# A change to a kernel

A Trainium2 kernel in raw Bass. Each change is traced through the code before it is run; then its result is given, and at the end why.

## The inputs

From the reference program:

~~~python
kernel_name = 'mk_gnn_preln_d2_gnn_r8_dc8ca7'
~~~

The reference program's inputs, by name, type and shape:

~~~text
x: float32 [1250, 768]
src: int32 [20000]
dst: int32 [20000]
edge_type_34: int32 [20000]
L0_gnn_W1: float32 [1024, 768]
L0_gnn_att_src1: float32 [8, 128]
L0_gnn_att_dst1: float32 [8, 128]
L0_gnn_b1: float32 [1024]
L0_gnn_W2: float32 [768, 1024]
L0_gnn_att_src2: float32 [1, 768]
L0_gnn_att_dst2: float32 [1, 768]
L0_gnn_b2: float32 [768]
L1_gnn_W_rel: float32 [34, 768, 768]
L1_gnn_W_root: float32 [768, 768]
L1_gnn_b_rgcn: float32 [768]
L1_gnn_W_gcn: float32 [768, 768]
L1_gnn_b_gcn: float32 [768]
~~~

## The kernel

This version passes the check below. Parts that the changes do not touch are left out, as marked.

~~~python
import concourse.bass as bass
from concourse import mybir
from contextlib import ExitStack
P = 128
NODES = 1250
DIM = 768
EDGES = 20000
HEADS, HEAD_DIM = 8, 128
RELATIONS = 34
NEG_SLOPE = 0.2
SOFTMAX_EPS = 1e-16
LN_EPS = 1e-5
NEGATIVE = -1e30
BIG = 3e38
NT = -(-NODES // P)
LAST = NODES - (NT - 1) * P
NP = NT * P
# ... lines 18 to 22 left out
REL_TILES = (EDGES - RELATIONS) // P + 1 + RELATIONS
# ... lines 24 to 26 left out
GT = 4
GROUPS = (EDGES - NT) // (GT * P) + 1 + NT
GROUPS += -GROUPS % 4
DST_TILES = GROUPS * GT
F_SRC, F_DLOC, F_REL, F_DREL, FIELDS = 0, 1, 2, 3, 4
TABLE_COLS = -(-REL_TILES // P)
CC = NP + RELATIONS
def gnn_kernel(nc, x, src, dst, etype, W1, as1, ad1, b1, W2, as2, ad2, b2,
               Wrel, Wroot, brg, Wgcn, bgcn, out):
    f32, bf16, i32, i16 = mybir.dt.float32, mybir.dt.bfloat16, mybir.dt.int32, mybir.dt.int16
    f32r = mybir.dt.float32r
    ALU, ACT, AX = mybir.AluOpType, mybir.ActivationFunctionType, mybir.AxisListType
    ds = bass.ds
# ... lines 40 to 57 left out
    with top:
# ... lines 59 to 62 left out
        def sem(name):
            return top.enter_context(nc.semaphore(name))
        keep = holder(top)
        PS = top.enter_context(nc.psum_tensor("PS", [P, 8, 512], f32))
        PSf = PS[:, :, :].rearrange("p b n -> p (b n)")
        def banks(b, n):
            return PSf[:, b * 512:b * 512 + n]
        iota = keep("iota", [P, P])
        iota16 = keep("iota16", [P, NP], i16)
        pidx = keep("pidx", [P, 1])
        ident = keep("ident", [P, P])
        tri = keep("tri", [P, P])
        ones = keep("ones", [P, P])
        eps_ln = keep("eps_ln", [P, 1])
        region_x = keep("region_x", [P, NT * DIM])
        region_h = keep("region_h", [P, NT * HEADS * HCOLS])
        dinv = keep("dinv", [P, NT])
        etab = keep("etab", [P, DST_TILES, FIELDS])
        rtab = keep("rtab", [P, REL_ROOM])
        pair_tile = keep("pair_tile", [P, NT, RELATIONS], bf16)
        pair_place = keep("pair_place", [P, NT, RELATIONS], bf16)
        rel_base = keep("rel_base", [1, RELATIONS], i32)
        slot_flat = keep("slot_flat", [P, DST_TILES])
        slot_of = keep("slot_of", [P, DST_TILES], i32)
        tile_rel = keep("tile_rel", [1, REL_TILES], i32)
        next_rel = keep("next_rel", [1, REL_TILES], i32)
# ... lines 89 to 94 stand in the diff
        uv2 = keep("uv2", [P, 2, NT])
        x_sb = region_x[:, :].rearrange("p (j i) -> p j i", i=DIM)
        x2 = x_sb
# ... lines 98 to 100 left out
        acc = region_h[:, 0:NT * DIM].rearrange("p (j c) -> p j c", c=DIM)
        s_chain, links = sem("dve_chain"), [0]
        def chain(dve):
            def link(ins):
                links[0] += 1
                ins.then_inc(s_chain, 1)
                dve.wait_ge(s_chain, links[0])
# ... lines 108 to 116 left out
        def scatter_all(pool, table, rows, slots, stage_row, stage_idx, done, staged):
            def send(c, half):
                nc.gpsimd.tensor_copy(stage_row[:EP, half, :, :], rows[:EP, ds(c * SB, SB), :])
                nc.gpsimd.tensor_copy(stage_idx[:EP, half, :], slots[:EP, ds(c * SB, SB)]).then_inc(staged, 1)
                pool.wait_ge(staged, c + 1)
                pool.sem_inc(s_go, 1)
# ... lines 123 to 127 left out
            with pool.Fori(1, EC // SB // 2) as i:
                for half in range(2):
                    pool.wait_ge(done[half], i * (16 * SB))
                    pool.sem_inc(s_go, 1)
# ... lines 132 to 134 left out
        def walk_columns(pool, groups, issue, collect, done):
            for half in range(2):
                issue(half, half)
            with pool.Fori(1, GROUPS // 4) as i:
                with pool.If(i * 4 < groups):
                    for half in range(2):
                        pool.wait_ge(done[half], i * (16 * SB))
                        pool.sem_inc(s_go, 1)
                        collect(i * 2 + (half - 2), half)
                        issue(i * 2 + half, half)
            steps = pool.snap((groups + 3) // 4)
            for half in range(2):
                pool.wait_ge(done[half], steps * (16 * SB))
                pool.sem_inc(s_go, 1)
# ... lines 149 to 156 left out
        def project_pe(pe, pj, source, input_ready, xT, rhs, beside=None):
# ... lines 158 to 167 left out
            for j in range(NT):
# ... lines 169 to 173 left out
                for k in range(pj.k):
                    at = 0
                    for w in pj.widths:
                        last = nc.tensor.matmul(banks(2 + 3 * (j % 2), 1536)[:, at:at + w],
                                                xT[:, j % 2, k, :], rhs[:, k, at:at + w],
                                                start=(k == 0), stop=(k == pj.k - 1))
                        at += w
                last.then_inc(pj.multiplied, 1)
                if beside is not None:
                    beside(j)
        def project_act(act, pj, xT, move=None):
            for j in range(NT):
# ... lines 186 to 188 left out
                if move is None:
# ... lines 190 to 208 left out
        def split_project_pe(pe, pj, source, input_ready, xhi, xlo, whi, wlo):
# ... lines 210 to 218 left out
            for j in range(NT):
# ... lines 220 to 224 left out
                for k in range(pj.k):
                    for n, (x_, w_) in enumerate(((xhi, whi), (xhi, wlo), (xlo, whi))):
                        at = 0
                        for w in pj.widths:
                            last = nc.tensor.matmul(banks(2 + 3 * (j % 2), 1536)[:, at:at + w],
                                                    x_[:, j % 2, k, :], w_[:, k, at:at + w],
                                                    start=(k == 0 and n == 0), stop=(k == pj.k - 1 and n == 2))
                            at += w
# ... lines 233 to 243 left out
        with ExitStack() as st:
# ... lines 245 to 264 left out
            with ExitStack() as st2:
                sb2 = holder(st2)
                ids = sb2("ids", [P, 3, EC], i32)
                cut = sb2("cut", [P, 2, EC], i32)
                keyd = sb2("keyd", [P, EC])
                keyx = sb2("keyx", [P, EC])
                edge0 = sb2("edge0", [P, 3], i32)
# ... lines 272 to 276 left out
                tot = sb2("tot", [P, NT])
                tiles = sb2("tiles", [P, NT])
                tilesi = sb2("tilesi", [P, NT], i32)
# ... lines 280 to 285 stand in the diff
                stage_idx = sb2("stage_idx", [P, 2, SB], i32)
                with nc.Block() as block:
                    @block.sync
# ... lines 289 to 305 left out
                    def _(pool):
                        pool.memset(x_sb[:, NT - 1, :], 0.0).then_inc(s_pad, 1)
                        pool.iota(iota16[:, :], [[1, NP]], base=0, channel_multiplier=0).then_inc(s_const, 1)
                        pool.iota(iota[:, :], [[1, P]], base=0, channel_multiplier=0,
                                  allow_small_or_imprecise_dtypes=True).then_inc(s_const, 1)
                        pool.iota(pidx[:, :], [[1, 1]], base=0, channel_multiplier=1,
                                  allow_small_or_imprecise_dtypes=True).then_inc(s_const, 1)
                        pool.wait_ge(s_pad_rows, 1)
                        pool.dma_start(dst_table.rearrange("(p a) f -> p (a f)", p=P),
                                       blank[:, :, :].rearrange("p a f -> p (a f)")).then_inc(s_tabs, 16)
                        pool.wait_ge(s_tabs, 16)
                        pool.wait_ge(s_pos, 1)
                        scatter_all(pool, dst_table, fields, pos_dst, stage_row, stage_idx, s_scat, s_stage)
# ... lines 319 to 339 left out
                    def _(dve):
# ... lines 341 to 346 left out
                        v.tensor_scalar(tri[:, :], iota[:, 0:P], pidx[:, :], None, ALU.is_gt)
                        v.tensor_scalar(ident[:, :], iota[:, 0:P], pidx[:, :], None, ALU.is_equal).then_inc(s_const, 1)
                        dve.wait_ge(s_ids, 96)
                        v.tensor_single_scalar(cut[:EP, 0, :], ids[:EP, 1, :], 7, ALU.arith_shift_right)
                        link(v.tensor_single_scalar(cut[:EP, 1, :], ids[:EP, 1, :], P - 1, ALU.bitwise_and))
# ... lines 352 to 365 left out
                        def places(key, nb, unit_shift, pos):
                            h, r = hot[:EP, 0:nb, :], run[:EP, 0:nb, :]
                            link(v.tensor_tensor(h, key[:EP, :].unsqueeze(1).to_broadcast([EP, nb, EC]),
                                                 iota[:EP, 0:nb].unsqueeze(2).to_broadcast([EP, nb, EC]), ALU.is_equal))
# ... lines 370 to 382 left out
                            link(v.scalar_tensor_tensor(off[:EP, 0:nb], base[:EP, 0:nb], float(2 ** unit_shift),
                                                        banks(b, 64)[:EP, 0:nb], ALU.mult, ALU.add))
                            link(v.scalar_tensor_tensor(off[:EP, 0:nb], off[:EP, 0:nb], -1.0, before[:EP, 0:nb],
                                                        ALU.add, ALU.subtract))
                            link(v.tensor_tensor(r, r, off[:EP, 0:nb].unsqueeze(2).to_broadcast([EP, nb, EC]), ALU.add))
# ... lines 388 to 390 left out
                        def group_of(units, nb, result):
                            c = cmps[:, :, :]
                            link(v.tensor_tensor(c, base[0:1, 0:nb].unsqueeze(1).to_broadcast([1, units, nb]),
                                                 iota[0:1, 0:units].unsqueeze(2).to_broadcast([1, units, nb]), ALU.is_le))
                            link(v.tensor_reduce(cmpr[0:1, 0:units], c, AX.X, ALU.add))
                            link(v.tensor_scalar(cmpr[0:1, 0:units], cmpr[0:1, 0:units], -1.0, None, ALU.add))
                            link(v.tensor_copy(result, cmpr[0:1, 0:units]))
                        places(keyd, NT, 9, pos_dst[:EP, :])
                        v.tensor_single_scalar(cut[:EP, 0, :], pos_dst[:EP, :], 7, ALU.arith_shift_right)
                        link(v.tensor_single_scalar(cut[:EP, 1, :], pos_dst[:EP, :], P - 1, ALU.bitwise_and))
                        v.tensor_copy(keyd[:EP, :], cut[:EP, 0, :])
                        link(v.tensor_copy(keyx[:EP, :], cut[:EP, 1, :]))
                        link(v.scalar_tensor_tensor(keyx[:EP, :], keyx[:EP, :], float(DST_TILES), keyd[:EP, :], ALU.mult, ALU.add))
# ... lines 404 to 410 stand in the diff
                                last = v.bn_stats(stats[:, j, c, :], x_sb[:, j, c * 384:(c + 1) * 384])
                        link(last)
                        for j in range(NT):
# ... lines 414 to 454 left out
        with ExitStack() as st:
            sb = holder(st)
            C = sb("C", [P, NT, CC])
            with ExitStack() as st2:
                sb2 = holder(st2)
                hot_src = sb2("hot_src", [P, GT, CC], bf16)
# ... lines 461 to 467 stand in the diff
                n_rel = sb2("n_rel", [P, RELATIONS])
                rtiles = sb2("rtiles", [P, RELATIONS])
                rtilesi = sb2("rtilesi", [P, RELATIONS], i32)
                rbase = sb2("rbase", [P, RELATIONS])
                pairi = region_x[:, NT * NP // 2:NT * NP // 2 + 2 * NT * RELATIONS].bitcast(i32).rearrange(
                    "p (o j r) -> p o j r", o=2, r=RELATIONS)
                started = sb2("started", [P, TABLE_COLS, RELATIONS])
                n_started = sb2("n_started", [P, TABLE_COLS])
# ... lines 476 to 483 stand in the diff
                    "pairs_counted", "pairs_present", "pairs_prefix", "rel_sizes_used", "slots_ready", "tile_rel_turned"))
                with nc.Block() as block:
                    @block.sync
                    def _(sp):
                        sp.dma_start(etab[:, :, :], dst_table.rearrange("(p t) f -> p t f", p=P)).then_inc(s_et, 16)
                        sp.wait_ge(s_inv, 1)
                        sp.dma_start(inv_count.rearrange("(j p r) o -> p j (r o)", p=P, r=RELATIONS), inv[:, :, :]).then_inc(s_moved, 16)
# ... lines 491 to 496 stand in the diff
                        nc.scalar.activation(deg[:, :], deg[:, :], ACT.Sqrt).then_inc(s_sqrt, 1)
                        for k in range(NT):
                            act.wait_ge(s_cT, k + 1)
                            nc.scalar.copy(CT[:, k, :], banks(3 * (k % 2), NP)).then_inc(s_cTe, 1)
                    @block.vector
                    def _(dve):
# ... lines 503 to 509 stand in the diff
                                               ALU.mult, ALU.add)
                        groups = dve.value_load(n_groups[0:1, 0:1], min_val=0, max_val=GROUPS)
                        with dve.Fori(0, GROUPS // 2) as i:
                            with dve.If(i * 2 < groups):
                                for u in range(2 * GT):
                                    t = i * (2 * GT) + u
                                    dve.wait_ge(s_used, t + 1)
                                    e = etab[:, ds(t, 1), :].rearrange("p o f -> p (o f)")
                                    v.tensor_scalar(hot_src[:, u % GT, 0:NP], iota16[:, :], e[:, F_SRC:F_SRC + 1], None, ALU.is_equal)
                                    v.tensor_scalar(hot_src[:, u % GT, NP:], iota16[:, 0:RELATIONS], e[:, F_REL:F_REL + 1], None, ALU.is_equal)
# ... lines 520 to 530 stand in the diff
                                        ALU.is_gt).then_inc(s_pres, 1)
                        link(v.tensor_scalar(inv[:, :, :], C[:, :, NP:], 1.0, None, ALU.max))
                        v.reciprocal(inv[:, :, :], inv[:, :, :]).then_inc(s_inv, 1)
                        link(v.tensor_reduce(deg[:, :], C[:, :, 0:NP], AX.X, ALU.add))
# ... lines 535 to 555 left out
                        link(v.tensor_single_scalar(pairi[:, 1, :, :], pairi[:, 0, :, :], P - 1, ALU.bitwise_and))
# ... lines 557 to 565 left out
                        for j in range(NT):
                            v.tensor_scalar(mask[:, j, :], C[:, j, 0:NP], 0.0, NEGATIVE, ALU.is_equal, ALU.mult)
# ... lines 568 to 573 left out
                        link(v.tensor_tensor(first[:, 1:], trel[:, 1:], trel[:, 0:REL_TILES - 1], ALU.not_equal))
                        link(v.scalar_tensor_tensor(first[:, :], trel[:, :], float(RELATIONS - 1), first[:, :], ALU.is_lt, ALU.mult))
                        link(v.scalar_tensor_tensor(first[:, :], trel[:, :], 1.0, first[:, :], ALU.add, ALU.mult))
                        v.tensor_copy(next_rel[:, :], first[:, :])
# ... lines 578 to 604 stand in the diff
                        nc.tensor.matmul(banks(6, NT * RELATIONS), ones[:, :], pflat, start=True, stop=True).then_inc(s_rpre, 1)
                        pe.wait_ge(s_counts, 1)
                        for k in range(NT):
                            if k >= 2:
                                pe.wait_ge(s_cTe, k - 1)
                            for j in range(NT):
                                last = nc.tensor.transpose(banks(3 * (k % 2), NP)[:, j * P:(j + 1) * P],
                                                           C[:, j, k * P:(k + 1) * P], ident[:, :])
# ... lines 613 to 619 left out
        with ExitStack() as st:
# ... lines 621 to 631 left out
            widx = sb("widx", [P, 2, SB], i32)
# ... lines 633 to 640 left out
            with nc.Block() as block:
                @block.sync
                def _(sp):
# ... lines 644 to 653 left out
                    def load(h, g):
                        sp.dma_start(rows_v[:, g, :], vr[ds(h, 1), 1, :].to_broadcast([P, NP])).then_inc(s_vm[g], 16)
                        sp.dma_start(rows_m[:, g, :], mr[ds(h, 1), :].to_broadcast([P, NP])).then_inc(s_vm[g], 16)
                    def store(h, g):
                        sp.wait_ge(s_hn, h + 3)
                        sp.sem_inc(s_go_sp, 1)
                        sp.dma_start(h1v[ds(h, 1), :, :, :].rearrange("o p j c -> (o p) j c"), hn[:, g, :, :]).then_inc(s_hd[g], 16)
                    for g in range(2):
                        load(g, g)
                    with sp.Fori(0, HEADS // 2 - 1) as i:
                        for g in range(2):
# ... lines 665 to 667 left out
                            sp.sem_inc(s_hfree, 1)
# ... lines 669 to 673 left out
                def _(pool):
                    def gather(c, half):
                        nc.gpsimd.tensor_copy(widx[:, half, :], slot_flat[:, ds(c * SB, SB)]).then_inc(s_ixs, 1)
                        pool.wait_ge(s_ixs, c + 1)
                        pool.sem_inc(s_go, 1)
# ... lines 679 to 681 left out
                    def keep_slots(c, half):
                        nc.gpsimd.tensor_copy(slot_of[:, ds(c * SB, SB)], got[:, half, :]).then_inc(s_kept, 1)
                        pool.wait_ge(s_kept, c + 3)
                        pool.sem_inc(s_go, 1)
                    groups = pool.value_load(n_groups[0:1, 0:1], min_val=1, max_val=GROUPS)
                    pool.sem_inc(s_kept, 2)
                    walk_columns(pool, groups, gather, keep_slots, s_sld)
                @block.scalar
                def _(act):
                    fill = msg_dram.rearrange("(t p) o -> t p o", p=P)
                    used = act.value_load(n_rel_tiles[0:1, 0:1], min_val=1, max_val=REL_TILES)
                    with act.Fori(0, REL_TILES // 2) as i:
                        with act.If(i * 2 >= used):
                            for u in range(2):
                                act.dma_start(fill[ds(i * 2 + u, 1), :, :].rearrange("o p n -> (o p) n"),
                                              region_h[:, 0:DIM]).then_inc(s_fill, 16)
                        with act.If(i * 2 < used):
                            act.sem_inc(s_fill, 32)
                    act.wait_ge(s_turned, 3)
                    nc.scalar.copy(m_sb[:, :], banks(0, P)[:80, :]).then_inc(s_rows, 1)
                    with act.Fori(0, HEADS // 2) as i:
                        for g in range(2):
                            h = i * 2 + g
                            act.wait_ge(s_vm[g], i * 32 + 32)
                            def leaky(k):
                                act.wait_ge(s_mm, h * NT + (k + 1))
                                nc.scalar.activation(tt[:, k % SLOTS, :], rows_v[:, g, :], ACT.Relu,
                                                     bias=u_pos[:, ds(h, 1), k:k + 1].rearrange("p o k -> p (o k)"),
# ... lines 710 to 718 left out
                def _(dve):
                    v = nc.vector
                    link = chain(dve)
                    for h in range(HEADS):
# ... lines 723 to 726 left out
                        dve.sem_inc(s_rowf, 1)
# ... lines 728 to 736 left out
                    with dve.Fori(0, HEADS // 2) as i:
                        for g in range(2):
# ... lines 739 to 743 left out
                            def shift(k):
                                dve.wait_ge(s_pre, h * NT + (k + 1))
                                v.scalar_tensor_tensor(tt[:, k % SLOTS, :], tt[:, k % SLOTS, :],
                                                       u_neg[:, ds(h, 1), k:k + 1].rearrange("p o k -> p (o k)"),
# ... lines 748 to 769 left out
                def _(pe):
                    pe.sem_inc(s_mm, SLOTS)
                    pe.sem_inc(s_hn, 2)
                    pe.sem_inc(s_hfree, 2)
# ... lines 774 to 776 left out
                    with pe.Fori(0, HEADS // 2) as i:
                        for g in range(2):
                            h = i * 2 + g
                            pe.wait_ge(s_hn, h + 1)
                            for k in range(NT):
                                pe.wait_ge(s_mul, h * NT + (k + 1))
                                for j in range(NT):
                                    last = nc.tensor.matmul(PS[:, 4 * g + j // 3, (j % 3) * HCOLS:(j % 3 + 1) * HCOLS],
                                                            tt[:, k % SLOTS, j * P:(j + 1) * P],
                                                            hA[:, k, ds(h, 1), :].rearrange("p o c -> p (o c)"),
                                                            start=(k == 0 and j % 3 == 0), stop=(k == NT - 1), skip_group_check=True)
                                last.then_inc(s_mm, 1)
        RQ = 4
        with ExitStack() as st:
# ... lines 791 to 809 left out
            with nc.Block() as block:
                @block.sync
                def _(sp):
                    sp.dma_start(w2[:, :, :], W2.rearrange("(k p) c -> p k c", p=P)).then_inc(s_w2, 16)
                    with nc.allow_non_contiguous_dma(reason="vectors as columns"):
                        sp.dma_start(att2[:, :, 0], as2.rearrange("o (k p) -> p (o k)", p=P)).then_inc(s_p2, 16)
                        sp.dma_start(att2[:, :, 1], ad2.rearrange("o (k p) -> p (o k)", p=P)).then_inc(s_p2, 16)
                        sp.dma_start(b1c[:, :], b1.rearrange("(k p) -> p k", p=P)).then_inc(s_p2, 16)
                    for j in range(NT):
                        if j >= 2:
                            sp.wait_ge(pj2.turned, j - 1)
                        sp.dma_start(h1[:, j % 2, :], h1_dram[j * P:(j + 1) * P, :]).then_inc(s_h1[j % 2], 16)
                    sp.wait_ge(s_rows, 4)
                    sp.dma_start(uv2_rows, rows2[:, :]).then_inc(s_moved, 16)
                    all_moved(sp, 1)
# ... lines 825 to 841 left out
                def _(dve):
# ... lines 843 to 845 left out
                    v.tensor_copy(iota_b[:, :], iota[:, :])
# ... lines 847 to 860 left out
                    for j in range(NT):
# ... lines 862 to 866 left out
                        for q, r in enumerate(relations(j)):
                            at = dve.value_load(rel_base[0:1, r:r + 1], min_val=0, max_val=REL_TILES - 1)
# ... lines 869 to 906 left out
        with ExitStack() as st:
# ... lines 908 to 926 left out
            with nc.Block() as block:
                @block.sync
                def _(sp):
                    sp.dma_start(row_a[:, :], row_of(uv2_rows, 0)).then_inc(s_ra, 16)
                    sp.dma_start(b2row[:, :], vector_row(b2, DIM)).then_inc(s_b2, 16)
                    sp.dma_start(ct_dram, CT[:, :, :].rearrange("p k d -> p (k d)")).then_inc(s_cto, 16)
                    sp.wait_ge(s_M2, 1)
                    sp.dma_start(row_a[:, :], row_of(uv2_rows, 1)).then_inc(s_ra, 16)
                    sp.wait_ge(s_rows, 5)
                    sp.dma_start(m2_rows, m2_sb[:, :]).then_inc(s_moved, 16)
                    all_moved(sp, 1)
                    sp.dma_start(row_m[:, :], row_of(m2_rows, 0)).then_inc(s_rm, 16)
                    sp.dma_start(x2[:, 0:NT - 1, :], x[0:(NT - 1) * P, :].rearrange("(j p) i -> p j i", p=P)).then_inc(s_x2, 16)
                    sp.wait_ge(s_xb, 1)
                    sp.dma_start(x2[:LAST, NT - 1, :], x[(NT - 1) * P:NODES, :]).then_inc(s_x2, 16)
                    sp.wait_ge(s_cto, 16)
                @block.gpsimd
                def _(pool):
                    def gather(c, half):
                        nc.gpsimd.tensor_copy(widx5[:, half, :], etab[:, ds(c * SB, SB), F_DREL]).then_inc(s_wst, 1)
                        pool.wait_ge(s_wst, c + 1)
                        pool.sem_inc(s_go, 1)
# ... lines 949 to 951 left out
                    def keep_weights(c, half):
                        nc.gpsimd.tensor_copy(weight[:, ds(c * SB, SB)], wst[:, half, :]).then_inc(s_wkeep, 1)
                        pool.wait_ge(s_wkeep, c + 3)
                        pool.sem_inc(s_go, 1)
                    groups = pool.value_load(n_groups[0:1, 0:1], min_val=1, max_val=GROUPS)
                    pool.sem_inc(s_wkeep, 2)
                    walk_columns(pool, groups, gather, keep_weights, s_wld)
                @block.scalar
                def _(act):
                    act.wait_ge(s_turned, 5)
                    nc.scalar.copy(m2_sb[:, :], banks(0, P)[:NT, :]).then_inc(s_rows, 1)
                    act.wait_ge(s_ra, 32)
                    for k in range(NT):
                        nc.scalar.activation(pr[:, k, :], row_a[:, :], ACT.Relu, bias=u2p[:, k:k + 1],
                                             scale=1.0 - NEG_SLOPE).then_inc(s_pre2, 1)
                    for k in range(NT):
                        act.wait_ge(s_sub2, k + 1)
                        nc.scalar.activation(pr[:, k, :], pr[:, k, :], ACT.Exp).then_inc(s_exp2, 1)
# ... lines 970 to 1027 left out
        with ExitStack() as st:
# ... lines 1029 to 1044 left out
            with nc.Block() as block:
                @block.sync
                def _(sp):
                    sp.dma_start(wr[:, :, :], Wroot.rearrange("(k p) o -> p k o", p=P)).then_inc(s_wr, 16)
                    sp.dma_start(brow[:, :], vector_row(brg, DIM)).then_inc(s_br, 16)
                    sp.dma_start(wraw[:, :, :], wv[:, 0, :, :]).then_inc(s_w, 16)
                    for j in range(NT):
                        sp.wait_ge(s_hb, j + 1)
                        sp.dma_start(h_dram[j * P:(j + 1) * P, :], hR[:, j, :]).then_inc(s_moved, 16)
                    all_moved(sp, NT)
                @block.scalar
                def _(act):
                    act.wait_ge(s_wr, 16)
                    split_weights_high(act, wr, wrhi, s_wrh)
                    act.wait_ge(s_mvb, 1)
                    nc.scalar.activation(rstd2[:, :], mv2[:, :, 1], ACT.Sqrt, bias=eps_ln[:, :]).then_inc(s_sqrt, 1)
                    act.wait_ge(s_lnb, 1)
                    for j in range(NT):
                        nc.scalar.activation(hR[:, j, :], x2[:, j, :], ACT.Relu, bias=nmr2[:, j:j + 1],
                                             scale=rstd2[:, j:j + 1]).then_inc(s_hb, 1)
                    for j in range(NT):
                        move_high(act, pj3, hThi, j)
                @block.vector
                def _(dve):
# ... lines 1069 to 1084 left out
                    for j in range(NT):
# ... lines 1086 to 1088 left out
                        v.tensor_tensor(acc[:, j, :], banks(2 + 3 * (j % 2), DIM), brow[:, :], ALU.add).then_inc(pj3.taken, 1)
                @block.tensor
                def _(pe):
                    pe.wait_ge(s_wrl, 1)
                    split_project_pe(pe, pj3, lambda j: hR[:, j, :], (s_hb, lambda j: j + 1), hThi, hTlo, wrhi, wrlo)
        with ExitStack() as st:
# ... lines 1095 to 1101 left out
            gidx = sb("gidx", [P, 2, 1], i32)
# ... lines 1103 to 1108 left out
            with nc.Block() as block:
                def pairs(eng):
                    return eng.value_load(n_rel_tiles[0:1, 0:1], min_val=1, max_val=TL)
                @block.sync
                def _(sp):
                    with sp.Fori(1, RELATIONS) as r:
                        sp.wait_ge(s_wlo, r)
                        sp.sem_inc(s_go_sp, 1)
                        sp.dma_start(wraw[:, :, :], wv[:, ds(r, 1), :, :].rearrange("p o k n -> p (o k) n")).then_inc(s_w, 16)
                    sp.wait_ge(s_w, 16 * RELATIONS)
                @block.gpsimd
                def _(pool):
                    def gather(t, n, u):
                        pool.wait_ge(s_tn, n)
                        nc.gpsimd.tensor_copy(gidx[:, u, :], rtab[:, ds(t, 1)]).then_inc(s_idx, 1)
                        pool.wait_ge(s_idx, n)
                        pool.sem_inc(s_go, 1)
# ... lines 1126 to 1129 left out
                    with pool.Fori(0, TL // 2) as i:
                        with pool.If(i * 2 < tiles):
# ... lines 1132 to 1134 left out
                def _(act):
# ... lines 1136 to 1145 left out
                    def store(t, u):
                        act.wait_ge(s_mo, t + 3)
                        act.dma_start(mv_[ds(t, 1), :, :].rearrange("o p n -> (o p) n"), mo[:, u, :]).then_inc(s_ms[u], 16)
                    tiles = pairs(act)
                    move(0, 0)
                    split(0, ds(0, 1))
                    with act.Fori(0, TL // 2) as i:
                        with act.If(i * 2 < tiles):
                            for u in range(2):
                                move(i * 2 + (u + 1), (u + 1) % 2)
                                nxt = act.value_load(next_rel[0:1, ds(i * 2 + u, 1)], min_val=0, max_val=RELATIONS - 1)
                                with act.If(nxt > 0):
                                    act.wait_ge(s_mt, i * 2 + (u + 2))
                                    split(nxt, ds(act.snap(nxt % 2), 1))
                                store(i * 2 + u, u)
                    stored = act.snap((tiles + 1) // 2)
                    for u in range(2):
                        act.wait_ge(s_ms[u], stored * 16)
                        act.sem_inc(s_go_sp, 1)
                @block.vector
                def _(dve):
# ... lines 1167 to 1183 left out
                    split(0, ds(0, 1))
                    with dve.Fori(0, TL // 2) as i:
                        with dve.If(i * 2 < tiles):
                            for u in range(2):
                                rest(i * 2 + (u + 1), (u + 1) % 2)
                                nxt = dve.value_load(next_rel[0:1, ds(i * 2 + u, 1)], min_val=0, max_val=RELATIONS - 1)
                                with dve.If(nxt > 0):
                                    split(nxt, ds(dve.snap(nxt % 2), 1))
                                with dve.If(i > 0):
                                    dve.wait_ge(s_ms[u], i * 16)
                                    dve.sem_inc(s_go_sp, 1)
                                take(i * 2 + u, u)
                @block.tensor
                def _(pe):
                    for s in (s_tn, s_tl, s_mt, s_mo):
                        pe.sem_inc(s, 2)
# ... lines 1200 to 1205 left out
                    def multiply(t, u):
                        r = pe.value_load(tile_rel[0:1, ds(t, 1)], min_val=0, max_val=RELATIONS - 1)
# ... lines 1208 to 1211 left out
                        for k in range(KD):
                            for n, (g, w_) in enumerate(((ghi, whi), (ghi, wlo), (glo, whi))):
                                for a, w in ((0, 512), (512, 256)):
                                    last = nc.tensor.matmul(banks(2 + 2 * u, DIM)[:, a:a + w], g[:, u, k, :],
                                                            w_[:, ds(slot, 1), k, a:a + w].rearrange("p o n -> p (o n)"),
# ... lines 1217 to 1220 left out
                    with pe.Fori(0, TL // 2) as i:
                        with pe.If(i * 2 < tiles):
# ... lines 1223 to 1231 left out
        with ExitStack() as st:
            sb = holder(st)
            RING = 2 * GT
            wg = sb("wg", [P, KD, DIM])
            mg = sb("mg", [P, RING, DIM])
            mhi = sb("mhi", [P, GT, DIM], f32r)
            mlo = sb("mlo", [P, GT, DIM], f32r)
            hotd = sb("hotd", [P, GT, P], f32r)
            midx = sb("midx", [P, RING, 1], i32)
            s_mg = [sem(f"messages_in{u}") for u in range(RING)]
            s_ix, s_mh, s_ml, s_us, s_ad = (sem(n) for n in (
                "slots_staged", "messages_hi", "messages_lo", "messages_used", "sum_added"))
            with nc.Block() as block:
                def pairs(eng):
                    return eng.value_load(n_groups[0:1, 0:1], min_val=0, max_val=GROUPS)
                @block.sync
                def _(sp):
                    sp.dma_start(wg[:, :, :], Wgcn.rearrange("(k p) o -> p k o", p=P)).then_inc(s_wg, 16)
                @block.gpsimd
                def _(pool):
                    groups = pairs(pool)
                    with pool.Fori(0, GROUPS // 2) as i:
                        with pool.If(i * 2 < groups):
                            for u in range(RING):
                                t = i * RING + u
                                pool.wait_ge(s_ml, t + 1)
                                nc.gpsimd.tensor_copy(midx[:, u, :], slot_of[:, ds(t, 1)]).then_inc(s_ix, 1)
                                pool.wait_ge(s_ix, t + 1)
                                pool.sem_inc(s_go, 1)
                                pool.indirect_dma_start(mg[:, u, :], None, msg_dram,
                                                        bass.IndirectOffsetOnAxis(midx[:, u, :], 0)).then_inc(s_mg[u], 16)
                @block.scalar
                def _(act):
                    groups = pairs(act)
                    with act.Fori(0, GROUPS // 2) as i:
                        with act.If(i * 2 < groups):
                            for u in range(RING):
                                act.wait_ge(s_mg[u], i * 16 + 16)
                                act.wait_ge(s_us, i * RING + (u + 1))
                                nc.scalar.activation(mhi[:, u % GT, :], mg[:, u, :], ACT.Identity,
                                                     scale=weight[:, ds(i * RING + u, 1)]).then_inc(s_mh, 1)
                    act.wait_ge(s_wg, 16)
                    split_weights_high(act, wg, wghi, s_wgh)
                @block.vector
                def _(dve):
                    v = nc.vector
                    groups = pairs(dve)
                    with dve.Fori(0, GROUPS // 2) as i:
                        with dve.If(i * 2 < groups):
                            for u in range(RING):
                                t = i * RING + u
                                dve.wait_ge(s_us, t + 1)
                                v.tensor_scalar(hotd[:, u % GT, :], iota16[:, 0:P], etab[:, ds(t, 1), F_DLOC], None, ALU.is_equal)
                                dve.wait_ge(s_mh, t + 1)
                                v.scalar_tensor_tensor(mlo[:, u % GT, :], mg[:, u, :], weight[:, ds(t, 1)],
# ... lines 1287 to 1313 stand in the diff
            Yhi = sb("Yhi", [P, NT, DIM], f32r)
            Ylo = sb("Ylo", [P, NT, DIM], f32r)
            craw = region_h[:, NT * DIM:NT * DIM + 2 * NP].rearrange("p (u k d) -> p u k d", u=2, k=NT)
# ... lines 1317 to 1323 left out
            with ExitStack() as st2:
# ... lines 1325 to 1328 left out
                with nc.Block() as block:
                    @block.sync
                    def _(sp):
                        sp.dma_start(bgrow[:, :], vector_row(bgcn, DIM)).then_inc(s_bg, 16)
                        for j in range(2):
                            load_counts(sp, j)
                    @block.scalar
                    def _(act):
                        move_high(act, pj4, cThi, 0)
                        for j in range(NT):
                            if j + 1 < NT:
                                move_high(act, pj4, cThi, j + 1)
                            act.wait_ge(pj4.multiplied, j + 1)
                            nc.scalar.activation(Yhi[:, j, :], banks(2 + 3 * (j % 2), DIM), ACT.Identity,
                                                 scale=dinv[:, j:j + 1]).then_inc(s_yh, 1)
                    @block.vector
                    def _(dve):
                        v = nc.vector
                        dve.wait_ge(s_bg, 16)
                        move_low(dve, pj4, cThi, cTlo, 0)
                        for j in range(NT):
                            if j + 1 < NT:
                                move_low(dve, pj4, cThi, cTlo, j + 1)
                            v.tensor_tensor(x2[:, j, :], x2[:, j, :], bgrow[:, :], ALU.add)
                            dve.wait_ge(s_yh, j + 1)
                            v.scalar_tensor_tensor(Ylo[:, j, :], banks(2 + 3 * (j % 2), DIM), dinv[:, j:j + 1],
                                                   Yhi[:, j, :].bitcast(f32), ALU.mult, ALU.subtract).then_inc(pj4.taken, 1)
                    @block.tensor
                    def _(pe):
                        split_project_pe(pe, pj4, lambda j: acc[:, j, :], (s_wgl, lambda j: 1), cThi, cTlo, wghi, wglo)
# ... lines 1359 to 1368 left out
                    def _(sp):
                        for j in range(2, NT):
                            sp.wait_ge(s_cl, j - 1)
                            load_counts(sp, j)
                            store(sp, j - 2)
                        for j in range(NT - 2, NT):
                            store(sp, j)
                        all_moved(sp, NT)
                    @block.scalar
                    def _(act):
                        for j in range(NT):
                            act.wait_ge(s_self, j + 1)
                            if j >= 2:
                                act.wait_ge(s_fm, j - 1)
                            nc.scalar.copy(chi[:, j % 2, :, :].rearrange("p k d -> p (k d)"),
                                           craw[:, j % 2, :, :].rearrange("p k d -> p (k d)")).then_inc(s_ch, 1)
# ... lines 1385 to 1402 left out
                    def _(pe):
                        for j in range(NT):
                            pe.wait_ge(s_cl, j + 1)
                            if j >= 4:
                                pe.wait_ge(s_fo, j - 3)
                            for k in range(NT):
                                for n, (c, y) in enumerate(((chi, Yhi), (chi, Ylo), (clo, Yhi))):
                                    for a, w in ((0, 512), (512, 256)):
                                        last = nc.tensor.matmul(banks(2 * (j % 4), DIM)[:, a:a + w], c[:, j % 2, k, :],
                                                                y[:, k, a:a + w], start=(k == 0 and n == 0),
                                                                stop=(k == NT - 1 and n == 2))
                            last.then_inc(s_fm, 1)
# ... lines 1415 to 1433 left out
~~~

## The check

Each version is built for the chip and then run in the instruction-level simulator with its race detector on. The run must end, and the outputs must be finite and agree with the reference within bounds. A version can fail by a data race, a semaphore race, a deadlock, NaN or inf, wrong values, a read of memory that it has not written, or a refusal by the build. The simulator fills memory that was never written with NaN and refuses most reads of bytes that still belong to an earlier tile.

## Change 1, to the kernel above

~~~diff
--- before.py
+++ after.py
@@ -89,6 +89,8 @@
         n_rel_tiles = keep("n_rel_tiles", [1, 1], i32)
         n_groups = keep("n_groups", [1, 1], i32)
         group_tile = keep("group_tile", [1, GROUPS], i32)
+        tile_ends = keep("tile_ends", [1, GROUPS + 1], i32)
+        zero16 = keep("zero16", [P, 512], bf16)
         pos_dst = keep("pos_dst", [P, EC], i32)
         weight = keep("weight", [P, DST_TILES])
         uv = keep("uv", [P, 2 * HEADS, NT])
@@ -280,6 +282,9 @@
                 base = sb2("base", [P, NT])
                 off = sb2("off", [P, NT])
                 cmpr = sb2("cmpr", [1, GROUPS])
+                ends = sb2("ends", [1, GROUPS + 1])
+                endi = sb2("endi", [1, 1], i32)
+                endf = sb2("endf", [1, 1])
                 cmps = sb2("cmps", [1, GROUPS, NT])
                 blank = sb2("blank", [P, DST_TILES, FIELDS])
                 stage_row = sb2("stage_row", [P, 2, SB, FIELDS])
@@ -404,7 +409,15 @@
                         v.tensor_copy(pos_dst[:EP, :], keyx[:EP, :]).then_inc(s_pos, 1)
                         group_of(GROUPS, NT, group_tile[:, :])
                         link(v.tensor_tensor(off[0:1, 0:NT], base[0:1, 0:NT], tiles[0:1, 0:NT], ALU.add))
-                        v.tensor_copy(n_groups[:, :], off[0:1, NT - 1:NT])
+                        link(v.tensor_copy(n_groups[:, :], off[0:1, NT - 1:NT]))
+                        link(v.tensor_single_scalar(endi[:, :], n_groups[:, :], 1, ALU.bitwise_and))
+                        link(v.tensor_copy(endf[:, :], endi[:, :]))
+                        link(v.tensor_tensor(endf[:, :], endf[:, :], off[0:1, NT - 1:NT], ALU.add))
+                        link(v.tensor_scalar(ends[:, :], iota[0:1, 0:GROUPS + 1], endf[:, :], None, ALU.is_equal))
+                        link(v.memset(ends[:, 0:1], 1.0))
+                        link(v.tensor_tensor(cmpr[:, 0:GROUPS - 1], cmpr[:, 0:GROUPS - 1], cmpr[:, 1:], ALU.not_equal))
+                        link(v.tensor_tensor(ends[:, 1:GROUPS], ends[:, 1:GROUPS], cmpr[:, 0:GROUPS - 1], ALU.max))
+                        v.tensor_copy(tile_ends[:, :], ends[:, :])
                         dve.wait_ge(s_x, 32)
                         for j in range(NT):
                             for c in range(2):
@@ -461,7 +474,6 @@
                 hot_dst = sb2("hot_dst", [P, GT, P], bf16)
                 inv = sb2("inv", [P, NT, RELATIONS])
                 deg = sb2("deg", [P, NT])
-                zero16 = sb2("zero16", [P, NT * RELATIONS], bf16)
                 present = sb2("present", [P, NT, RELATIONS])
                 slots = sb2("slots", [P, NT, RELATIONS])
                 in_tile = sb2("in_tile", [P, NT, RELATIONS])
@@ -476,8 +488,8 @@
                 trel = sb2("trel", [1, REL_TILES])
                 first = sb2("first", [1, REL_TILES])
                 s_counts = sem("counts_done")
-                s_et, s_z16, s_hot, s_used, s_add = (sem(n) for n in (
-                    "etab_in", "zeros_ready", "hot_ready", "hot_used", "group_added"))
+                s_et, s_z16, s_c0, s_hot, s_used, s_add = (sem(n) for n in (
+                    "etab_in", "zeros_ready", "counts_blank", "hot_ready", "hot_used", "group_added"))
                 s_inv, s_cT, s_cTe, s_deg = (sem(n) for n in (
                     "inv_ready", "ct_turned", "ct_moved", "deg_ready"))
                 s_pc, s_pres, s_rpre, s_rn, s_slot, s_trel = (sem(n) for n in (
@@ -491,6 +503,9 @@
                         sp.wait_ge(s_slot, 1)
                         sp.dma_start(slot_table.rearrange("(j p r) o -> p j (r o)", p=P, r=RELATIONS), slots[:, :, :]).then_inc(s_moved, 16)
                         all_moved(sp, 2)
+                    @block.gpsimd
+                    def _(pool):
+                        pool.memset(C[:, :, :].rearrange("p j c -> p (j c)"), 0.0).then_inc(s_c0, 1)
                     @block.scalar
                     def _(act):
                         act.wait_ge(s_deg, 1)
@@ -503,7 +518,6 @@
                         v = nc.vector
                         link = chain(dve)
                         v.memset(zero16[:, :], 0.0).then_inc(s_z16, 1)
-                        link(v.memset(C[:, :, :].rearrange("p j c -> p (j c)"), 0.0))
                         dve.wait_ge(s_et, 16)
                         v.memset(rtab[:, :], 0.0)
                         v.scalar_tensor_tensor(slot_flat[:, :], etab[:, :, F_SRC], float(RELATIONS), etab[:, :, F_REL],
@@ -520,11 +534,16 @@
                                     v.tensor_scalar(hot_dst[:, u % GT, :], iota16[:, 0:P], e[:, F_DLOC:F_DLOC + 1], None, ALU.is_equal).then_inc(s_hot, 1)
                                 for g in range(2):
                                     at = dve.value_load(group_tile[0:1, ds(i * 2 + g, 1)], min_val=0, max_val=NT - 1)
-                                    dve.wait_ge(s_used, i * (2 * GT) + (g + 1) * GT + GT)
-                                    dve.wait_ge(s_add, i * 2 + (g + 2))
-                                    c = C[:, ds(at, 1), :].rearrange("p o c -> p (o c)")
-                                    v.tensor_tensor(c, c, banks(3 * g, CC), ALU.add).then_inc(s_add, 1)
-                        dve.wait_ge(s_add, (groups + 1) // 2 * 2 + 2)
+                                    ends_here = dve.value_load(tile_ends[0:1, ds(i * 2 + (g + 1), 1)], min_val=0, max_val=1)
+                                    with dve.If(ends_here > 0):
+                                        dve.wait_ge(s_c0, 1)
+                                        dve.wait_ge(s_used, i * (2 * GT) + (g + 1) * GT + GT)
+                                        dve.wait_ge(s_add, i * 2 + (g + 1))
+                                        c = C[:, ds(at, 1), :].rearrange("p o c -> p (o c)")
+                                        v.tensor_tensor(c, c, banks(0, CC), ALU.add).then_inc(s_add, 1)
+                                    with dve.If(ends_here < 1):
+                                        dve.sem_inc(s_add, 1)
+                        dve.wait_ge(s_add, (groups + 1) // 2 * 2 + 1)
                         dve.sem_inc(s_counts, 1)
                         dve.wait_ge(s_pc, 1)
                         v.tensor_scalar(present[:, :, :].rearrange("p j r -> p (j r)"), banks(6, NT * RELATIONS), 0.0, None,
@@ -578,27 +597,33 @@
                     @block.tensor
                     def _(pe):
                         pe.wait_ge(s_z16, 1)
-                        nc.tensor.matmul(banks(6, NT * RELATIONS), zero16[:, 0:P], zero16[:, :], start=True, stop=False)
+                        nc.tensor.matmul(banks(6, NT * RELATIONS), zero16[:, 0:P], zero16[:, 0:NT * RELATIONS], start=True, stop=False)
                         pe.sem_inc(s_used, GT)
-                        pe.sem_inc(s_add, 2)
+                        pe.sem_inc(s_add, 1)
                         groups = pe.value_load(n_groups[0:1, 0:1], min_val=0, max_val=GROUPS)
                         with pe.Fori(0, GROUPS // 2) as i:
                             with pe.If(i * 2 < groups):
                                 for g in range(2):
-                                    pe.wait_ge(s_add, i * 2 + (g + 1))
+                                    starts = pe.value_load(tile_ends[0:1, ds(i * 2 + g, 1)], min_val=0, max_val=1)
+                                    with pe.If(starts > 0):
+                                        pe.wait_ge(s_add, i * 2 + (g + 1))
+                                        for a in range(0, CC, 512):
+                                            w = min(512, CC - a)
+                                            nc.tensor.matmul(banks(0, 1536)[:, a:a + w], zero16[:, 0:P], zero16[:, 0:w],
+                                                             start=True, stop=True)
                                     for q in range(GT):
                                         u = g * GT + q
                                         pe.wait_ge(s_hot, i * (2 * GT) + (u + 1))
                                         for a in range(0, CC, 512):
                                             w = min(512, CC - a)
-                                            last = nc.tensor.matmul(banks(3 * g, 1536)[:, a:a + w], hot_dst[:, q, :], hot_src[:, q, a:a + w],
-                                                                    start=(q == 0), stop=(q == GT - 1))
+                                            last = nc.tensor.matmul(banks(0, 1536)[:, a:a + w], hot_dst[:, q, :], hot_src[:, q, a:a + w],
+                                                                    start=False, stop=(q == GT - 1), skip_group_check=True)
                                         for j in range(NT):
                                             last = nc.tensor.matmul(banks(6, 512)[:, j * RELATIONS:(j + 1) * RELATIONS],
                                                                     hot_src[:, q, j * P:(j + 1) * P], hot_src[:, q, NP:],
                                                                     start=False, stop=False, skip_group_check=True)
                                         last.then_inc(s_used, 1)
-                        nc.tensor.matmul(banks(6, NT * RELATIONS), zero16[:, 0:P], zero16[:, :], start=False, stop=True).then_inc(s_pc, 1)
+                        nc.tensor.matmul(banks(6, NT * RELATIONS), zero16[:, 0:P], zero16[:, 0:NT * RELATIONS], start=False, stop=True).then_inc(s_pc, 1)
                         pe.wait_ge(s_pres, 1)
                         pflat = present[:, :, :].rearrange("p j r -> p (j r)")
                         nc.tensor.matmul(banks(7, NT * RELATIONS), tri[:, :], pflat, start=True, stop=True)
@@ -1287,27 +1312,37 @@
                                                        mhi[:, u % GT, :].bitcast(f32), ALU.mult, ALU.subtract).then_inc(s_ml, 1)
                             for g in range(2):
                                 at = dve.value_load(group_tile[0:1, ds(i * 2 + g, 1)], min_val=0, max_val=NT - 1)
-                                dve.wait_ge(s_us, i * RING + (GT * (g + 1) + GT))
-                                dve.wait_ge(s_ad, i * 2 + (g + 2))
-                                a = acc[:, ds(at, 1), :].rearrange("p o c -> p (o c)")
-                                v.tensor_tensor(a, a, banks(2 * g, DIM), ALU.add).then_inc(s_ad, 1)
+                                ends_here = dve.value_load(tile_ends[0:1, ds(i * 2 + (g + 1), 1)], min_val=0, max_val=1)
+                                with dve.If(ends_here > 0):
+                                    dve.wait_ge(s_us, i * RING + (GT * (g + 1) + GT))
+                                    dve.wait_ge(s_ad, i * 2 + (g + 1))
+                                    a = acc[:, ds(at, 1), :].rearrange("p o c -> p (o c)")
+                                    v.tensor_tensor(a, a, banks(0, DIM), ALU.add).then_inc(s_ad, 1)
+                                with dve.If(ends_here < 1):
+                                    dve.sem_inc(s_ad, 1)
                     split_weights_low(dve, wg, wghi, wglo, s_wgh, s_wgl)
                 @block.tensor
                 def _(pe):
                     pe.sem_inc(s_us, GT)
                     pe.sem_inc(s_ml, RING)
-                    pe.sem_inc(s_ad, 2)
+                    pe.sem_inc(s_ad, 1)
                     groups = pairs(pe)
                     with pe.Fori(0, GROUPS // 2) as i:
                         with pe.If(i * 2 < groups):
                             for g in range(2):
-                                pe.wait_ge(s_ad, i * 2 + (g + 1))
+                                starts = pe.value_load(tile_ends[0:1, ds(i * 2 + g, 1)], min_val=0, max_val=1)
+                                with pe.If(starts > 0):
+                                    pe.wait_ge(s_ad, i * 2 + (g + 1))
+                                    for a, w in ((0, 512), (512, 256)):
+                                        nc.tensor.matmul(banks(0, DIM)[:, a:a + w], zero16[:, 0:P], zero16[:, 0:w],
+                                                         start=True, stop=True)
                                 for q in range(GT):
                                     pe.wait_ge(s_ml, i * RING + (g * GT + q + 1) + RING)
                                     for part in (mhi, mlo):
                                         for a, w in ((0, 512), (512, 256)):
-                                            last = nc.tensor.matmul(banks(2 * g, DIM)[:, a:a + w], hotd[:, q, :], part[:, q, a:a + w],
-                                                                    start=(q == 0 and part is mhi), stop=(q == GT - 1 and part is mlo))
+                                            last = nc.tensor.matmul(banks(0, DIM)[:, a:a + w], hotd[:, q, :], part[:, q, a:a + w],
+                                                                    start=False, stop=(q == GT - 1 and part is mlo),
+                                                                    skip_group_check=True)
                                     last.then_inc(s_us, 1)
         with ExitStack() as st:
             sb = holder(st)
~~~

### Trace

**Step 1. Hunks in order.**
- Keeps: `tile_ends` [1, 53] i32 and `zero16` [P, 512] bf16 become permanent.
- Phase 1 buffers: `ends` [1, 53], `endi`, `endf`.
- Phase 1 DVE: a chain writes `tile_ends`, and the `n_groups` copy is now linked.
- Count block: the local `zero16` goes, and semaphore `s_c0` arrives.
- New gpsimd body: memset of `C`, `s_c0` +1. The DVE memset of `C` goes.
- Count DVE: the add runs only where `ends_here > 0`, from banks 0 to 2, otherwise `dve.sem_inc(s_add, 1)`. The final wait is `... + 1`.
- Count PE: `s_add` starts at 1. A zero matmul opens each tile, and every group accumulates in banks 0 to 2.
- Message block: the same scheme with `s_ad`, banks 0 and 1, and `acc`.

**Step 2. Constants.** (20000 - 10)//512 = 39, plus 1 plus 10 gives 50, and `GROUPS += -GROUPS % 4` gives 52. Both loops have at most 26 trips. `ends` has 53 entries and `iota[0:1, 0:GROUPS + 1]` fits in 128 columns. The highest `tile_ends` index read is 25*2 + 2 = 52, the last element.

**Step 3. Is `tile_ends` right?** `group_of` leaves in `cmpr` the tile of each group, since a `base` entry at or below g counts. `not_equal` of neighbours g and g+1 marks `ends[g+1]`. The output trails the shifted input by one element, so an ascending pass reads each value before overwriting it; fp32 `tensor_tensor` has only 1x. For a total of 41, `endi` = 1 and `endf` = 42, so `ends[42]` is 1; groups 40 and 41 both belong to tile 9, so no mark falls at 41. For a total of 42, `endf` = 42. `ends[0]` is set by the memset, and each dependent operation is linked. The closing `tensor_copy` is read only in later blocks, where `n_groups` also crosses, and it is followed by `link(last)` on the same in-order engine.

**Step 4. Is PSUM accumulation sound?** CC = 1314, pieces 512, 512, 290, in banks 0, 1, 2. Bank 6 still holds the pair counts. The zero matmul with `start=True` clears the bits, writes zeros and sets the bits on its columns; all 128 output partitions are covered. Later `start=False` matmuls therefore add. In the message block the pieces 512 and 256 use banks 0 and 1. bf16 zeros before f32r operands only leave fp32 zeros in PSUM. Values are right when the order holds.

**Step 5. Zero sources.** `zero16` is written by `v.memset(zero16[:, :], 0.0).then_inc(s_z16, 1)`, and PE has `pe.wait_ge(s_z16, 1)`. The keep survives into the message block. `C` is SBUF, legal for gpsimd. The DVE waits `s_c0` before its first add, and all later DVE reads of `C` follow that add. The removed memset carried only its own link.

**Step 6. Deadlock?** In trip i, hot tile u=7 needs `s_used` 8i+8. With the initial 4, that is PE finishing group 2i. Group 2i opens at `s_add` 2i+1, which the previous trips supply. The g=0 add needs `s_used` 8i+8, available. If g=1 starts a tile, PE needs `s_add` 2i+2, supplied by the g=0 step. The g=1 add needs 8i+12, available after group 2i+1. The last wait for 41 groups is 43: 1 plus 42 increments. No cycle appears.

**Step 7. Can the wrong increment meet PE's wait?** Two kinds now share `s_add`: `v.tensor_tensor(c, c, banks(0, CC), ALU.add).then_inc(s_add, 1)`, which fires on completion, and `dve.sem_inc(s_add, 1)`, a sequencer operation. The Trainium skill, in the page on PSUM, states that a sequencer increment waits only for prior instructions to be dispatched, not finished. The non-end branch contains no wait.

Take tile A ending at even group 2i and tile B holding groups 2i+1 and 2i+2. Before g=0's add, `s_add` is 2i+1. The DVE issues the add over 1314 columns. It then loads `tile_ends[2i+2]` = 0 and executes `dve.sem_inc(s_add, 1)`, giving 2i+2 with the add still reading banks 0 to 2. PE, at g=1 with `starts` = 1, has `pe.wait_ge(s_add, i * 2 + (g + 1))`, that is 2i+2. It is met by the increment meant for group 2i+1. PE then writes the zero matmul into the banks being read.

**Step 8. Does another line close it?** The DVE's `s_used` wait sits inside the end branch and is skipped for g=1. The `s_add` wait is inside it too. `value_load` reads `tile_ends`, which has no dependence on the add. Next trip's hot waits come after the stray increment. When the end is at g=1, the next trip's u=4 needs `s_used` 8(i+1)+5, so PE has already opened group 2(i+1), and that open required the add's increment with no substitute available. Only ends at g=0 are exposed.

**Step 9. Does an end at g=0 occur?** A full tile has 128 of 1250 nodes; if destinations are spread evenly, that is about 2048 edges, right at 4*512, so tiles take 4 or 5 groups. The first 5-group tile shifts the parity and puts an end at an even index, followed by a tile of several groups. The drawn edges are not printed, but ten tiles of exactly 4 is unlikely.

**Step 10. Message block.** `v.tensor_tensor(a, a, banks(0, DIM), ALU.add).then_inc(s_ad, 1)` and `dve.sem_inc(s_ad, 1)` have the same shape; PE waits `s_ad` 2i+2 and overwrites banks 0 and 1. The count block meets the problem first.

**Step 11. Space.** Keeps grow by 212 + 1024 bytes per partition, and the count block gives back 680. Many allocations are left out, so no total can be formed.

**Step 12. Forecast.** Marks, accumulation and counts hold. The fault is that the completion increment of an add and the sequencer increment after it are not ordered, and either can satisfy PE's wait at 2i+2. That should be reported as a semaphore race on `s_add`. The closest alternative is a report of its consequence, the PSUM data race on banks 0 to 2. A pass would need no exposed end at g=0 to occur.

Verdict before the run: it fails with a semaphore race (chance of passing: 17 in 100).

### Result

The version failed with a semaphore race.

~~~text
SemaphoreRace: DVE (I-1226) increments semaphore 137:group_added from 14 to 15 and is not ordered after PE (I-1470)'s wait for it >= 14, which can be met by DVE (I-1168) (incremented it to 14) and also by this update: on hardware the wait may pass after either.
~~~

## Trying a fix

Step 7 found it, at i = 6: I-1168 is group 12's add, taking `s_add` to 14, I-1226 group 13's `dve.sem_inc`, and I-1470 PE's wait for 14. The substitute increment must wait for earlier ones; step 10's `s_ad` needs this too.

~~~diff
--- before.py
+++ after.py
@@ -543,4 +543,5 @@
                                         v.tensor_tensor(c, c, banks(0, CC), ALU.add).then_inc(s_add, 1)
                                     with dve.If(ends_here < 1):
+                                        dve.wait_ge(s_add, i * 2 + (g + 1))
                                         dve.sem_inc(s_add, 1)
                         dve.wait_ge(s_add, (groups + 1) // 2 * 2 + 1)
@@ -1320,4 +1321,5 @@
                                     v.tensor_tensor(a, a, banks(0, DIM), ALU.add).then_inc(s_ad, 1)
                                 with dve.If(ends_here < 1):
+                                    dve.wait_ge(s_ad, i * 2 + (g + 1))
                                     dve.sem_inc(s_ad, 1)
                     split_weights_low(dve, wg, wghi, wglo, s_wgh, s_wgl)
~~~

For group 13 the new wait asks for 14, so its increment follows all that PE's wait counts, group 12's add included. The wait needs only PE's first increment and those of earlier groups, so no cycle arises, and totals stay the same. `s_ad` follows the same count. What remains is a fault hidden behind the first one, such as the untested message block with bf16 zeros before f32r matmuls; a pass is likely. Chance of passing: 85 in 100.

The patched version passed the check.

The run confirms both waits together: no race, the run ends and the outputs agree, bf16 zeros before f32r matmuls included; the patched version was not run on a chip. The patch cures the fault and keeps the change. It gives up DVE's sequencer running past an unfinished add at a non-end group. The `s_ad` wait follows from the code, but no run tested that hunk alone.

## Why change 1 failed

The message states the deciding rule: a wait that a later, unordered update can also meet is a race. An uncounted increment is safe when it comes after the wait, or after the increments that the wait counted.

Before the change, `dve.wait_ge(s_add, i * 2 + (g + 2))` stood before every group's add, and every increment in DVE's loop was the completion increment of an add, so that second order held. The new plain branch dropped it.

A chip would be exposed too: PE's zero matmul could overwrite the banks during DVE's read, giving a bank collision or wrong counts (not run).

The trace in hindsight. The forecast was right: step 7 named the semaphore and the two kinds of increment. Step 8's "Only ends at g=0 are exposed" holds: after an end at g=1, hot tile u=4 of the next trip needs `s_used` 8(i+1)+5, hence one tile of the newly opened group. Recounts agree: 52 groups, last index 52, 43 for 41 groups, 212 + 1024 bytes against 680. Step 9 rested on a guess about the edges; the message bears out only its conclusion that an end at g=0 occurs, since a group at an even index ended a tile. Step 10 named the twin on `s_ad`; the failing run stopped before it, and the patched version has a wait there too.

To carry over. When a conditional replaces a completion increment by a plain `sem_inc` on the same semaphore, check that, for each wait that does not count it, the plain increment is ordered after that wait or after the increments that the wait counts. Otherwise it can meet another engine's wait in place of an engine instruction that has not finished. A wait in the plain branch, as in the patch, is one way to give that order.
